# A change to a kernel

A Trainium2 kernel in Tile for eight cores. Each change is traced through the code before it is run; then its result is given, and at the end why.

## The inputs

From the reference program:

~~~python
kernel_name = 'mk_vit_tower_d1_tok_img1024_r4_37e685'
~~~

The reference program's inputs, by name, type and shape, before any split over the cores:

~~~text
x: bfloat16 [64, 3, 96, 96]
L0_tok_W: bfloat16 [256, 768]
L0_tok_b: bfloat16 [256]
L0_tok_cls_token: bfloat16 [1, 1, 256]
L0_tok_pos_enc: bfloat16 [1, 37, 256]
L0_attn_time_mix_k: bfloat16 [256]
L0_attn_time_mix_v: bfloat16 [256]
L0_attn_time_mix_r: bfloat16 [256]
L0_attn_time_decay: bfloat16 [256]
L0_attn_time_first: bfloat16 [256]
L0_attn_Wk: bfloat16 [256, 256]
L0_attn_Wv: bfloat16 [256, 256]
L0_attn_Wr: bfloat16 [256, 256]
L0_attn_Wo: bfloat16 [256, 256]
L0_attn_ln_w: bfloat16 [256]
L0_attn_ln_b: bfloat16 [256]
L0_ffn_w_gate: bfloat16 [704, 256]
L0_ffn_w_up: bfloat16 [704, 256]
L0_ffn_w_down: bfloat16 [256, 704]
~~~

## The kernel

This version passes the check below. Lines that stand in the diff are not repeated here, as marked.

~~~python
import ml_dtypes
import numpy as np
from concourse import mybir
from concourse.masks import make_identity
BF = mybir.dt.bfloat16
F16 = mybir.dt.float16
F32R = mybir.dt.float32r
F32 = mybir.dt.float32
I32 = mybir.dt.int32
I16 = mybir.dt.int16
ALU = mybir.AluOpType
ACTF = mybir.ActivationFunctionType
AX = mybir.AxisListType
NB = 8
T = 37
NT = NB * T
TP = T + 1
NP = NB * TP
D = 256
TILES = [(0, 128), (128, 128), (256, 40)]
CHUNKS = [(0, 128), (128, 128), (256, 96), (352, 128), (480, 128), (608, 96)]
EPS = 1e-5
NUDGE = 1.0 - 2.0**-22
def input_shard_spec():
    rows4 = ("core_b", "hbm")
    allc = ("core_a", "core_b", "hbm")
    return {
        "x": (allc, None, None, None),
        "L0_attn_Wk": (rows4, "core_a"),
        "L0_attn_Wv": (rows4, "core_a"),
        "L0_attn_Wr": (rows4, "core_a"),
        "L0_attn_Wo": (rows4, "core_a"),
        "L0_attn_time_mix_k": ("core_a",),
        "L0_attn_time_mix_v": ("core_a",),
        "L0_attn_time_mix_r": ("core_a",),
        "L0_ffn_w_gate": (rows4, "core_a"),
        "L0_ffn_w_up": (rows4, "core_a"),
        "L0_ffn_w_down": (allc, None),
    }
def kernel(tc, ins, outs):
    nc = tc.nc
    out = outs[0]
    groups = [list(range(8))]
    onehot_np = np.zeros((39, NT), np.float32)
    for b in range(NB):
        for t in range(T):
# ... lines 47 to 55 stand in the diff
        tc.sbuf_pool(name="wk", bufs=3) as wk,
        tc.psum_pool(name="ps", bufs=1) as ps,
    ):
        mm = lambda name, shape=(128, 2, 512), dt=F32: ps.tile(list(shape), dt, name=name, tag="mm2", bufs=3)
        tp = lambda shape, name, dt=BF: ps.tile(shape, dt, name=name, tag="tp", bufs=2)
        bc = lambda ap, n: ap.unsqueeze(2).broadcast_to([ap.shape[0], ap.shape[1], n])
        w_sb = sb.tile([128, 2, 768], BF, name="w_sb")
        x_sb = sb.tile([96, 3, 768], BF, name="x_sb")
        aw = sb.tile([64, 4, 128], BF, name="aw")
        qw = sb.tile([128, 688], BF, name="qw")
        tmix = sb.tile([128, 3], BF, name="tmix")
        pv = sb.tile([128, 8], BF, name="pv")
        posb = sb.tile([39, D], BF, name="posb")
        onehot = sb.tile([39, NT], BF, name="onehot")
        ident = sb.tile([128, 128], BF, name="ident")
        ident32 = sb.tile([128, 128], F32, name="ident32")
        wmop = sb.tile([128, 512], BF, name="wmop")
        man = tc.manual_schedule(engines={ET.PE, ET.Activation, ET.DVE, ET.Pool, ET.SP})
# ... lines 74 to 105 stand in the diff
        zero = sb.tile([128, NP], F32, name="zero")
        mhalf = sb.tile([128, 2], F32, name="mhalf")
        xqz = sb.tile([128, 2, 168], F32R, name="xqz")
        dsnd = sb.tile([128, 6, 32], BF, name="dsnd")
        nc.vector.memset(xTv[:, :, :, 0:1], 0.0)
        xtv = xtT[:, :, 0:NP].rearrange("p k (b t) -> p k b t", t=TP)
        nc.vector.memset(xtv[:, :, :, 0:1].bitcast(F32), 0.0)
        nc.vector.memset(xtT[:, :, NP : NP + 2].bitcast(F32), 0.0)
        nc.vector.memset(mhalf[:], -0.5)
        nc.vector.memset(zero[:], 0.0)
        def warm(k):
            wt = mm("warm")
            for _ in range(k):
                nc.tensor.matmul(wt[:, 0, :], wmop[:, 0:128], wmop[:], start=True, stop=True)
        qmax = sb.tile([128, 43], F32, name="qmax")
        qsc = sb.tile([128, 43], F32, name="qsc")
        qinv = sb.tile([128, 43], F32, name="qinv")
        qx = sb.tile([128, 43, 16], F32, name="qx")
        qm = sb.tile([128, 43, 16], BF, name="qm")
        qt = sb.tile([128, 43, 16], F32, name="qt")
        wq = sb.tile([128, 512], F32, name="wq")
        wqd = sb.tile([128, 176], BF, name="wqd")
# ... lines 128 to 142 stand in the diff
        mixs = sb.tile([128, 2, 3], F32, name="mixs")
        xcs = []
        def xcopy(c):
            xc = wk.tile([96, 6, 128], BF, name="xc")
            nc.vector.tensor_copy(
                xc.rearrange("p n (q e) -> p n q e", e=16),
                x_sb[:, c, :].rearrange("p (q n e) -> p n q e", q=8, e=16),
            )
            xcs.append(xc)
        def xpart(c):
            xtp = tp([128, 6, 96], "xtp")
            for nw in range(6):
                nc.tensor.transpose(xtp[:, nw, :], xcs[c][:, nw, :], ident[0:96, 0:96])
            src = xtp.rearrange("p w (n h b) -> p h b n w", h=2, b=8)
            for h in range(2):
                dst = xTv[:, 2 * c + h, :, 1:].rearrange("p b (n w) -> p b n w", w=6)
                (nc.vector.tensor_copy if h == 0 else nc.scalar.copy)(dst, src[:, h])
        def wpart(hf):
            wtp = mm("wtp", (128, 2, 1024), BF)
            for f in range(6):
# ... lines 163 to 181 stand in the diff
        nc.vector.tensor_copy(mixs[:, 0, :], tmix[:])
        nc.vector.tensor_scalar(mixs[:, 1, :], tmix[:], -1.0, 1.0, ALU.mult, ALU.add)
        for i in range(3):
            for j in range(2):
                if i < 2:
                    nc.vector.tensor_scalar(asnd[:, 2 * i + j], apt[:, i, :], mixs[:, j, i : i + 1], None, ALU.mult)
# ... lines 188 to 194 stand in the diff
                incs.append(
                    cc.remote_dma_broadcast_einops(
                        arcvs[g][:], asnd[:, lo:hi], remote_sem=cc.sems[g], repeat="R p j f -> S p j R f"
                    )
# ... lines 199 to 210 stand in the diff
        dec = sb.tile([128, 2], F32, name="dec")
        dec2 = sb.tile([128, 2], F32, name="dec2")
        decf = sb.tile([128, 2, NP], F32, name="decf")
        nc.scalar.copy(pvf[:], pv[:, 0:6])
        nc.scalar.activation(first[:], pv[:, 6:8], ACTF.Exp)
        nc.scalar.activation(silu1[:], zero[:, 0:1], ACTF.Silu)
        nc.scalar.activation(dec[:], pvf[:, 4:6], ACTF.Tanh, scale=0.5)
# ... lines 218 to 235 stand in the diff
        rrs = [wk.tile([128, 2], F32, name="rr") for _ in range(3)]
        def stat(i):
            nc.vector.bn_stats(sts[i][0 : TILES[i][1]], hs[i])
        def aggr(i):
            n = TILES[i][1]
# ... lines 241 to 247 stand in the diff
        stat(2)
        aggr(1)
        aggr(2)
        xps = [tp([128, NT], "xps", F32) for _ in range(2)]
        for i, (t0, n) in enumerate(TILES):
            xh = wk.tile([128, 256], F32, name="xh")
            nc.vector.tensor_scalar(xh[0:n], hs[i], mvs[i][0:n, 0:1], rrs[i][0:n, 1:2], ALU.subtract, ALU.mult)
            for k in range(2):
                nc.tensor.transpose(xps[k][:, t0 : t0 + n], xh[0:n, k * 128 : k * 128 + 128], ident32[0:n, 0:n])
            if i < 2:
                warm(1)
# ... lines 259 to 274 stand in the diff
            qsc[:, 0:32].rearrange("p (g j) -> p g j", g=4).unsqueeze(3).broadcast_to([128, 4, 8, 16]),
            ALU.mult,
        )
        fsnd = sb.tile([128, 352], F32R, name="fsnd")
        frcv = sb.tile([128, 8, 352], F32R, name="frcv")
        drcv = sb.tile([128, 8, 6, 32], BF, name="drcv")
        def gather_gate_up():
            fpt = tp([128, 4, 88], "fpt", F32)
            for g in range(4):
                nc.tensor.transpose(fpt[:, g, :], wq[0:88, g * 128 : g * 128 + 128], ident32[0:88, 0:88])
            for g in range(2):
                nc.scalar.copy(
                    fsnd[:, g * 176 : g * 176 + 176].rearrange("p (i j) -> p j i", i=16),
                    fpt[:, 2 * g : 2 * g + 2, :].rearrange("p a b -> p (a b)").rearrange("p (j i) -> p j i", i=16),
                )
        krs, vps = [mm("kr0"), None], None
        zT = sb.tile([128, 2, NT], F32R, name="zT")
        v37 = lambda a: a.rearrange("p (b t) -> p b t", t=TP)[:, :, 0:T]
        for m in range(2):
            if m == 1:
                krs[1] = mm("kr1")
            kr = krs[m]
            for i in range(3):
                if i == 2 and m == 0:
                    vps = mm("vps")
                dst = kr[:, i, 0:NP] if i < 2 else vps[:, m, 0:NP]
                for j in range(2):
                    for k in range(2):
                        nc.tensor.matmul(
                            dst,
                            arv[2 * i + j][:, k, 128 * m : 128 * m + 128],
                            xtT[:, k, 1 - j : 1 - j + NP],
                            start=(j == 0 and k == 0),
                            stop=(j == 1 and k == 1),
                        )
            S = wk.tile([128, NP], F32, name="S")
            nc.vector.tensor_tensor_scan(S[:], decf[:, m, :], kr[:, 0, 0:NP], 0.0, ALU.mult, ALU.add)
            G = wk.tile([128, NP], F32, name="G")
            nc.vector.scalar_tensor_tensor(G[:], S[:], first[:, m : m + 1], kr[:, 0, 0:NP], ALU.mult, ALU.add)
            th = wk.tile([128, NP], F32, name="th")
            nc.scalar.activation(th[:], kr[:, 1, 0:NP], ACTF.Tanh, scale=0.5)
            VR = wk.tile([128, NP], F32, name="VR")
            nc.vector.scalar_tensor_tensor(VR[:], th[:], 1.0, vps[:, m, 0:NP], ALU.add, ALU.mult)
            (nc.gpsimd if m == 0 else nc.vector).tensor_tensor(
# ... lines 319 to 371 stand in the diff
            y = ypss[i]
# ... lines 373 to 379 stand in the diff
                hc[0:n], y.rearrange("p (k j i) -> p k i j", k=2, i=16), ACTF.Identity, bias=mv[0:n, 0:1], scale=-1.0
            )
            ve = wk.tile([128, 1], F32, name="ve2")
            rr = wk.tile([128, 1], F32, name="rr2")
            nc.vector.tensor_scalar(ve[0:n], mv[0:n, 1:2], EPS, None, ALU.add)
# ... lines 385 to 428 stand in the diff
            nc.scalar.copy(h2s[i][0:n], ypss[i])
        def gate_up(i):
            if i < 2:
                gps, ups = mm("gps"), mm("ups")
                n = TILES[i][1]
                for w, dst in ((0, gps), (176, ups)):
                    for s in range(2):
                        for k in range(2):
                            nc.tensor.matmul(
                                dst[0:n, s, 0:352],
                                xqTs[i][:, k, 0:n],
                                frcv_v[:, 2 * s : 2 * s + 2, k, w : w + 176],
                                start=(k == 0),
                                stop=(k == 1),
                            )
                return gps[0:n, :, 0:352], ups[0:n, :, 0:352]
            gu = mm("gu2")
            for a, w in ((0, 0), (1, 176)):
                for s in range(2):
                    for k in range(2):
                        nc.tensor.matmul(
                            gu[0:104, a, 0:352],
                            xqz[:, k, 64 - 64 * s : 168 - 64 * s],
                            frcv_v[:, 2 * s : 2 * s + 2, k, w : w + 176],
                            start=(s == 0 and k == 0),
# ... lines 454 to 461 stand in the diff
            p = n if i < 2 else 104
            B = 2 * H
# ... lines 464 to 552 stand in the diff
            (nc.sync, nc.scalar, nc.sync)[i].dma_start(out=of[t0 : t0 + n], in_=orcvs[i][0:n])
~~~

## The check

Each version is built for the chip and then run in the instruction-level simulator with its race detector on. The run must end, and the outputs must be finite and agree with the reference within bounds. A version can fail by a data race, a semaphore race, a deadlock, NaN or inf, wrong values, a read of memory that it has not written, or a refusal by the build. The simulator fills memory that was never written with NaN and refuses most reads of bytes that still belong to an earlier tile. Tile gives a tile its slot at its first write; tiles of one tag take their slots in the order in which the code first writes them, while other ready work may be reordered; a deadlock over slots is found when the kernel is built.

## Change 1, to the kernel above

~~~diff
--- before.py
+++ after.py
@@ -47,9 +47,6 @@
             onehot_np[t, b * T + t] = 1.0
             onehot_np[37 if t else 38, b * T + t] = 1.0
     onehot_d = nc.inline_tensor(onehot_np.astype(ml_dtypes.bfloat16), name="onehotc")
-    def step(g, times=1):
-        for _ in range(times):
-            next(g, None)
     ET = mybir.EngineType
     with (
         tc.sbuf_pool(name="sb", bufs=1) as sb,
@@ -74,32 +71,36 @@
         man.__enter__()
         nc.vector.memset(qw[64:128, 0:512], 0.0)
         nc.vector.memset(wmop[:], 0.0)
+        make_identity(nc, ident32[:])
+        nc.gpsimd.tensor_copy(ident[:], ident32[:])
         xv = ins["x"].rearrange("b c (g q) w -> c g b (q w)", q=8)
         wv = ins["L0_tok_W"][:, :].rearrange("(h p) f -> h p f", p=128)
-        for i, n in enumerate(("gate", "up")):
-            nc.scalar.dma_start(
+        for c in range(3):
+            nc.sync.dma_start(out=x_sb[:, c, :], in_=xv[c])
+        for hf in range(2):
+            nc.scalar.dma_start(out=w_sb[:, hf, :], in_=wv[hf])
+        for eng, (i, n) in ((nc.scalar, (1, "up")), (nc.gpsimd, (0, "gate"))):
+            eng.dma_start(
                 out=qw[0:88, 256 * i : 256 * i + 256].rearrange("p (g c) -> p g c", g=2),
                 in_=ins["L0_ffn_w_" + n][:, :].rearrange("(g p) c -> p g c", g=2),
             )
-        nc.scalar.dma_start(out=w_sb[:, 0, :], in_=wv[0])
-        for c in range(3):
-            nc.sync.dma_start(out=x_sb[:, c, :], in_=xv[c])
-        nc.sync.dma_start(out=w_sb[:, 1, :], in_=wv[1])
         for i, n in enumerate(("Wk", "Wr", "Wv", "Wo")):
             nc.sync.dma_start(out=aw[:, i, :], in_=ins["L0_attn_" + n][:, :])
         nc.sync.dma_start(out=onehot[:], in_=onehot_d[:, :])
+        for i, n in enumerate("krv"):
+            nc.gpsimd.dma_start(
+                out=tmix[:, i : i + 1], in_=ins["L0_attn_time_mix_" + n][:].rearrange("(p o) -> p o", o=1)
+            )
         nc.gpsimd.dma_start(
             out=qw[:, 512:688], in_=ins["L0_ffn_w_down"][:, :].rearrange("r (P f) -> P r f", P=4)
         )
-        make_identity(nc, ident32[:])
-        nc.gpsimd.tensor_copy(ident[:], ident32[:])
-        for i, n in enumerate("krv"):
-            nc.gpsimd.dma_start(
-                out=tmix[:, i : i + 1], in_=ins["L0_attn_time_mix_" + n][:].rearrange("(p o) -> p o", o=1)
-            )
         nc.gpsimd.dma_start(out=posb[0:37, :], in_=ins["L0_tok_pos_enc"][0])
         nc.gpsimd.dma_start(out=posb[37:38, :], in_=ins["L0_tok_b"][:].rearrange("(o d) -> o d", o=1))
         nc.gpsimd.dma_start(out=posb[38:39, :], in_=ins["L0_tok_cls_token"][0])
+        for i, n in enumerate(("ln_w", "ln_b", "time_decay", "time_first")):
+            nc.gpsimd.dma_start(
+                out=pv[:, 2 * i : 2 * i + 2], in_=ins["L0_attn_" + n][:].rearrange("(k p) -> p k", p=128)
+            )
         xT = sb.tile([128, 6, NT], BF, name="xT")
         xTv = xT.rearrange("p f (b t) -> p f b t", t=T)
         xtT = sb.tile([128, 2, NP + 2], F32R, name="xtT")
@@ -128,15 +129,6 @@
         wd2 = sb.tile([32, 4, 176], BF, name="wd2")
         qwv = qw.rearrange("p (b e) -> p b e", e=16)
         C32 = 2.0**22
-        nc.vector.tensor_reduce(qmax[:], qwv, AX.X, ALU.max, apply_absolute_value=True)
-        nc.vector.tensor_scalar(qsc[:], qmax[:], 1.0 / 6.0, 1e-12, ALU.mult, ALU.max)
-        nc.vector.reciprocal(qinv[:], qsc[:])
-        nc.vector.tensor_scalar(qinv[:], qinv[:], NUDGE, None, ALU.mult)
-        nc.gpsimd.tensor_tensor(qx[:], qwv, bc(qinv[:], 16), ALU.mult)
-        for i, n in enumerate(("ln_w", "ln_b", "time_decay", "time_first")):
-            nc.gpsimd.dma_start(
-                out=pv[:, 2 * i : 2 * i + 2], in_=ins["L0_attn_" + n][:].rearrange("(k p) -> p k", p=128)
-            )
         wT = sb.tile([128, 6, 256], BF, name="wT")
         asnd = sb.tile([128, 7, 64], F32R, name="asnd")
         arcvs = [sb.tile([128, j, 8, 64], F32R, name="arcv%d" % i) for i, j in enumerate((2, 2, 3))]
@@ -163,19 +155,19 @@
                 nc.tensor.transpose(
                     wtp[:, 0, f * 128 : f * 128 + 128], w_sb[:, hf, f * 128 : f * 128 + 128], ident[:]
                 )
-            nc.scalar.copy(
+            (nc.scalar.copy if hf == 0 else nc.vector.tensor_copy)(
                 wT[:, :, hf * 128 : hf * 128 + 128], wtp[:, 0, 0:768].rearrange("p (f d) -> p f d", f=6)
             )
-        warm(8)
+        warm(6)
         xcopy(0)
+        xcopy(1)
         xpart(0)
-        wpart(0)
-        xcopy(1)
         xcopy(2)
         xpart(1)
         xpart(2)
+        wpart(0)
         wpart(1)
-        nc.scalar.activation(qm[:], qx[:], ACTF.Abs, scale=C32)
+        warm(2)
         apt = tp([128, 4, 64], "apt")
         for i in range(4):
             nc.tensor.transpose(apt[:, i, :], aw[:, i, :], ident[0:64, 0:64])
@@ -188,7 +180,10 @@
                 else:
                     nc.scalar.activation(asnd[:, 2 * i + j], apt[:, i, :], ACTF.Copy, scale=mixs[:, j, i : i + 1])
         nc.scalar.activation(asnd[:, 6], apt[:, 3, :], ACTF.Copy, scale=0.5)
-        nc.vector.tensor_scalar(qm[:], qm[:], 1.5 * C32, None, ALU.max)
+        nc.vector.tensor_reduce(qmax[:], qwv, AX.X, ALU.max, apply_absolute_value=True)
+        nc.vector.tensor_scalar(qsc[:], qmax[:], 1.0 / 6.0, 1e-12, ALU.mult, ALU.max)
+        nc.vector.reciprocal(qinv[:], qsc[:])
+        nc.vector.tensor_scalar(qinv[:], qinv[:], NUDGE, None, ALU.mult)
         with tc.collective(replica_groups=groups, shared_outs=[a[:] for a in arcvs], sems=3) as cc:
             incs = []
             for g, (lo, hi) in enumerate(((0, 2), (2, 4), (4, 7))):
@@ -199,12 +194,12 @@
                 )
             for g in range(3):
                 cc.wait_inc(cc.sems[g], incs[g], acquire=[arcvs[g][:]])
+        nc.gpsimd.tensor_tensor(qx[:], qwv, bc(qinv[:], 16), ALU.mult)
         arv = [a[:, j].rearrange("p (k P) f -> p k (P f)", k=2) for a in arcvs for j in range(a.shape[1])]
         G_, D_ = (0, 32), (32, 43)
         def round_fp4(lo, hi):
             nc.gpsimd.tensor_tensor(qt[:, lo:hi], qx[:, lo:hi], qm[:, lo:hi], ALU.add)
             nc.gpsimd.tensor_tensor(qx[:, lo:hi], qt[:, lo:hi], qm[:, lo:hi], ALU.subtract)
-        round_fp4(*G_)
         pvf = sb.tile([128, 6], F32, name="pvf")
         first = sb.tile([128, 2], F32, name="first")
         silu1 = sb.tile([128, 1], F32, name="silu1")
@@ -218,18 +213,16 @@
         nc.scalar.activation(dec2[:], dec[:], ACTF.Copy, scale=0.5, bias=0.5)
         for k in range(2):
             nc.scalar.activation(decf[:, k, :], zero[:], ACTF.Identity, bias=dec2[:, k : k + 1])
+        nc.scalar.activation(qm[:], qx[:], ACTF.Abs, scale=C32)
         hs, ha = [], []
         hpa, hpb = mm("hpa"), mm("hpb")
         for i, (t0, n) in enumerate(TILES):
             hs.append((hpa, hpa, hpb)[i][0:n, i % 2, 0:256])
-        for fs in ((0,), (1,), (2,), (3, 4, 5, 6)):
-            for i, (t0, n) in enumerate(TILES):
-                for f in fs:
-                    if f < 6:
-                        nc.tensor.matmul(hs[i], xT[:, f, t0 : t0 + n], wT[:, f, :], start=(f == 0), stop=False)
-                    else:
-                        nc.tensor.matmul(hs[i], onehot[:, t0 : t0 + n], posb[:], start=False, stop=True)
-        warm(6)
+        for i, (t0, n) in enumerate(TILES):
+            for f in range(6):
+                nc.tensor.matmul(hs[i], xT[:, f, t0 : t0 + n], wT[:, f, :], start=(f == 0), stop=False)
+            nc.tensor.matmul(hs[i], onehot[:, t0 : t0 + n], posb[:], start=False, stop=True)
+        warm(5)
         sts = [wk.tile([128, 6], F32, name="st") for _ in range(3)]
         mvs = [wk.tile([128, 2], F32, name="mv") for _ in range(3)]
         ves = [wk.tile([128, 2], F32, name="ve") for _ in range(3)]
@@ -241,7 +234,8 @@
             mv, ve, rr = mvs[i], ves[i], rrs[i]
             nc.vector.bn_aggr(mv[0:n], sts[i][0:n])
             nc.vector.tensor_scalar(ve[0:n, 1:2], mv[0:n, 1:2], 1.0 + EPS, EPS * EPS, ALU.mult, ALU.add)
-            nc.gpsimd.tensor_tensor(rr[0:n, 1:2], ve[0:n, 1:2], mhalf[0:n, 1:2], ALU.pow)
+            nc.vector.tensor_scalar(ve[0:n, 0:1], mv[0:n, 1:2], EPS, None, ALU.add)
+            nc.gpsimd.tensor_tensor(rr[0:n], ve[0:n], mhalf[0:n], ALU.pow)
         stat(0)
         stat(1)
         aggr(0)
@@ -259,16 +253,16 @@
         xpv = [a.rearrange("p (b t) -> p b t", t=T) for a in xps]
         nc.scalar.activation(xtv[:, 1, :, 1:], xpv[1], ACTF.Identity, bias=pvf[:, 3:4], scale=pvf[:, 1:2])
         nc.vector.tensor_scalar(xtv[:, 0, :, 1:], xpv[0], pvf[:, 0:1], pvf[:, 2:3], ALU.mult, ALU.add)
+        nc.vector.tensor_scalar(qm[:], qm[:], 1.5 * C32, None, ALU.max)
         nc.gpsimd.memset(decf.rearrange("p k (b t) -> p k b t", t=TP)[:, :, :, 0:1], 0.0)
         for i, (t0, n) in enumerate(TILES):
             s1 = wk.tile([128, 2], F32, name="s1")
-            nc.gpsimd.tensor_scalar(ves[i][0:n, 0:1], mvs[i][0:n, 1:2], EPS, None, ALU.add)
-            nc.gpsimd.tensor_tensor(rrs[i][0:n, 0:1], ves[i][0:n, 0:1], mhalf[0:n, 0:1], ALU.pow)
             nc.gpsimd.tensor_scalar(s1[0:n, 0:1], rrs[i][0:n, 0:1], 1.0, None, ALU.add)
             nc.gpsimd.tensor_scalar(s1[0:n, 1:2], mvs[i][0:n, 0:1], rrs[i][0:n, 0:1], -1.0, ALU.mult, ALU.mult)
             hat = wk.tile([128, 256], F32, name="hat")
             nc.scalar.activation(hat[0:n], hs[i], ACTF.Identity, bias=s1[0:n, 1:2], scale=s1[0:n, 0:1])
             ha.append(hat)
+        round_fp4(*G_)
         nc.gpsimd.tensor_tensor(
             wq.rearrange("p (g i j) -> p g j i", g=4, i=16),
             qx[:, 0:32, :].rearrange("p (g j) i -> p g j i", g=4),
@@ -319,53 +313,57 @@
                 zT[:, m, :].rearrange("p (b t) -> p b t", t=T), v37(G), v37(VR), ALU.mult
             )
         gather_gate_up()
-        with tc.collective(replica_groups=groups, shared_outs=[frcv[:], drcv[:]], sems=2) as cc:
-            inc = cc.remote_dma_broadcast_einops(frcv[:], fsnd[:], remote_sem=cc.sems[0], repeat="R p f -> S p R f")
-            round_fp4(*D_)
-            nc.gpsimd.tensor_tensor(
-                wqd.rearrange("p (i j) -> p j i", i=16), qx[:, 32:43, :], bc(qsc[:, 32:43], 16), ALU.mult
-            )
-            for P in range(4):
-                nc.sync.dma_start(out=wd2[:, P, :], in_=wqd[32 * P : 32 * P + 32, :])
-            wd2f = wd2.rearrange("p a b -> p (a b)")
-            nc.gpsimd.memset(dsnd[96:128], 0.0)
-            def down_shard():
-                dpt = tp([128, 6, 32], "dpt")
-                for ch in range(6):
-                    o, n = CHUNKS[ch]
-                    nc.tensor.transpose(dpt[0:n, ch, :], wd2f[:, o : o + n], ident[0:32, 0:32])
-                nc.scalar.copy(dsnd[0:96], dpt[0:96])
-                for s in range(2):
-                    nc.scalar.copy(dsnd[96:128, 3 * s : 3 * s + 2], dpt[96:128, 3 * s : 3 * s + 2])
-            hqs = [sb.tile([128, 736 if i < 2 else 384], BF, name="hq%d" % i) for i in range(3)]
-            nc.gpsimd.memset(xqz[:].bitcast(F32), 0.0)
-            for i in range(3):
-                nc.gpsimd.memset(hqs[i][:, 704 if i < 2 else 352 :], 0.0)
-            ypss = []
-            for i, (t0, n) in enumerate(TILES):
-                if i != 1:
-                    yps = mm("yps")
-                y = yps[0:n, i % 2, 0:256]
-                nc.tensor.matmul(y, ident32[0:n, 0:n], ha[i][0:n], start=True, stop=False)
-                for k in range(2):
-                    nc.tensor.matmul(y, zT[:, k, t0 : t0 + n], arv[6][:, k, :], start=False, stop=(k == 1))
-                ypss.append(y)
-            warm(8)
-            down_shard()
-            warm(6)
-            inc2 = cc.remote_dma_broadcast_einops(
-                drcv.rearrange("p r a b -> p r (a b)"),
-                dsnd.rearrange("p a b -> p (a b)"),
-                remote_sem=cc.sems[1],
-                repeat="R p f -> S p R f",
-            )
-            cc.wait_inc(cc.sems[0], inc, acquire=[frcv[:]])
-            cc.wait_inc(cc.sems[1], inc2, acquire=[drcv[:]])
         frcv_v = frcv.rearrange("p (k P) f -> p P k f", k=2)
-        h2s, xqTs = [None] * 3, [None] * 3
+        ocs = [sb.tile([128, 256], BF, name="oc%d" % i) for i in range(3)]
+        orcvs = [sb.tile([128, 8, 256], BF, name="orcv%d" % i) for i in range(3)]
+        col = tc.collective(
+            replica_groups=groups,
+            shared_outs=[frcv[:], drcv[:]] + [orcvs[i][0 : TILES[i][1]] for i in range(3)],
+            sems=5,
+        )
+        cc = col.__enter__()
+        incs = [cc.remote_dma_broadcast_einops(frcv[:], fsnd[:], remote_sem=cc.sems[0], repeat="R p f -> S p R f")]
+        round_fp4(*D_)
+        nc.gpsimd.tensor_tensor(
+            wqd.rearrange("p (i j) -> p j i", i=16), qx[:, 32:43, :], bc(qsc[:, 32:43], 16), ALU.mult
+        )
+        for P in range(4):
+            nc.sync.dma_start(out=wd2[:, P, :], in_=wqd[32 * P : 32 * P + 32, :])
+        wd2f = wd2.rearrange("p a b -> p (a b)")
+        hqs = [sb.tile([128, 736 if i < 2 else 384], BF, name="hq%d" % i) for i in range(3)]
         r6c = sb.tile([128, 2], F32, name="r6c")
+        nc.gpsimd.memset(dsnd[96:128], 0.0)
+        nc.gpsimd.memset(xqz[:].bitcast(F32), 0.0)
+        for i in range(3):
+            nc.gpsimd.memset(hqs[i][:, 704 if i < 2 else 352 :], 0.0)
         nc.gpsimd.memset(r6c[:, 0:1], 1.0 / 6.0)
         nc.gpsimd.memset(r6c[:, 1:2], -NUDGE)
+        def down_shard():
+            dpt = tp([128, 6, 32], "dpt")
+            for ch in range(6):
+                o, n = CHUNKS[ch]
+                nc.tensor.transpose(dpt[0:n, ch, :], wd2f[:, o : o + n], ident[0:32, 0:32])
+            nc.scalar.copy(dsnd[0:96], dpt[0:96])
+            for s in range(2):
+                nc.scalar.copy(dsnd[96:128, 3 * s : 3 * s + 2], dpt[96:128, 3 * s : 3 * s + 2])
+            incs.append(
+                cc.remote_dma_broadcast_einops(
+                    drcv.rearrange("p r a b -> p r (a b)"),
+                    dsnd.rearrange("p a b -> p (a b)"),
+                    remote_sem=cc.sems[1],
+                    repeat="R p f -> S p R f",
+                )
+            )
+        ypss = []
+        for i, (t0, n) in enumerate(TILES):
+            if i != 1:
+                yps = mm("yps")
+            ypss.append(yps[0:n, i % 2, 0:256])
+            nc.tensor.matmul(ypss[i], ident32[0:n, 0:n], ha[i][0:n], start=True, stop=False)
+        for i, (t0, n) in enumerate(TILES):
+            for k in range(2):
+                nc.tensor.matmul(ypss[i], zT[:, k, t0 : t0 + n], arv[6][:, k, :], start=False, stop=(k == 1))
+        h2s, xqTs = [None] * 3, [None] * 3
         def ln2(i):
             t0, n = TILES[i]
             eng = nc.gpsimd if i == 2 else nc.vector
@@ -373,7 +371,7 @@
             st = wk.tile([128, 6], F32, name="st2")
             mv = wk.tile([128, 2], F32, name="mv2")
             nc.vector.bn_stats(st[0:n], y)
-            yield
+            yield "stats"
             nc.vector.bn_aggr(mv[0:n], st[0:n])
             hc = wk.tile([128, 2, 16, 8], F32, name="hc")
             nc.scalar.activation(
@@ -385,44 +383,45 @@
             nc.gpsimd.tensor_tensor(rr[0:n], ve[0:n], mhalf[0:n, 0:1], ALU.pow)
             r6 = wk.tile([128, 2], F32, name="r6")
             nc.gpsimd.tensor_tensor(r6[0:n], rr[0:n].broadcast_to([n, 2]), r6c[0:n], ALU.mult)
-            yield
+            yield "aggr"
             bm = wk.tile([128, 2, 8], F32, name="bm")
             nc.vector.tensor_reduce(
                 bm[0:n], hc[0:n].rearrange("p k i j -> p k j i"), AX.X, ALU.max, apply_absolute_value=True
             )
-            yield
+            yield "red"
             sc = wk.tile([128, 2, 8], F32, name="sc")
             iv = wk.tile([128, 2, 8], F32, name="iv")
             nc.vector.tensor_scalar(sc[0:n], bm[0:n], r6[0:n, 0:1], 1e-12, ALU.mult, ALU.max)
-            yield
+            yield "sc"
             nc.vector.reciprocal(iv[0:n], sc[0:n])
-            yield
+            yield "rec"
             nc.vector.tensor_scalar(iv[0:n], iv[0:n], r6[0:n, 1:2], None, ALU.mult)
-            yield
+            yield "iv"
             bci = lambda a: a.unsqueeze(2).broadcast_to([n, 2, 16, 8])
             xn = wk.tile([128, 2, 16, 8], F32, name="xn")
             M = wk.tile([128, 2, 16, 8], BF, name="M")
             eng.tensor_tensor(xn[0:n], hc[0:n], bci(iv[0:n]), ALU.mult)
+            yield "xn"
             nc.scalar.activation(M[0:n], xn[0:n], ACTF.Abs, scale=C32)
-            yield
+            yield "abs"
             nc.vector.tensor_scalar(M[0:n], M[0:n], 1.5 * C32, None, ALU.max)
-            yield
+            yield "max"
             eng.tensor_tensor(xn[0:n], xn[0:n], M[0:n], ALU.add)
-            yield
+            yield "add"
             eng.tensor_tensor(xn[0:n], xn[0:n], M[0:n], ALU.subtract)
-            yield
+            yield "sub"
             xq = wk.tile([128, 2, 16, 8], F32, name="xq")
             eng.tensor_tensor(xq[0:n], xn[0:n], bci(sc[0:n]), ALU.mult)
             xqp = tp([128, 2, 128], "xqp", F32)
             for k in range(2):
                 nc.tensor.transpose(xqp[:, k, 0:n], xq[0:n, k].rearrange("p i j -> p (i j)"), ident32[0:n, 0:n])
+            yield "xq"
             if i < 2:
-                xqT = sb.tile([128, 2, 128], F32R, name="xqT_%d" % i)
-                nc.scalar.copy(xqT[:, :, 0:n], xqp[:, :, 0:n])
-                xqTs[i] = xqT
+                xqTs[i] = sb.tile([128, 2, 128], F32R, name="xqT_%d" % i)
+                nc.scalar.copy(xqTs[i][:, :, 0:n], xqp[:, :, 0:n])
             else:
                 nc.scalar.copy(xqz[:, :, 64 : 64 + n], xqp[:, :, 0:n])
-            yield
+            yield "copy"
         def keep_h2(i):
             n = TILES[i][1]
             h2s[i] = sb.tile([128, 256], F32, name="h2_%d" % i)
@@ -454,8 +453,6 @@
                             stop=(s == 1 and k == 1),
                         )
             return gu[0:104, 0:1, 0:352], gu[0:104, 1:2, 0:352]
-        ocs = [sb.tile([128, 256], BF, name="oc%d" % i) for i in range(3)]
-        orcvs = [sb.tile([128, 8, 256], BF, name="orcv%d" % i) for i in range(3)]
         def ffn(i):
             t0, n = TILES[i]
             H = 2 if i < 2 else 1
@@ -464,89 +461,93 @@
             gv, uv = gate_up(i)
             sg = sb.tile([128, H, 352], F32, name="sg%d" % i)
             nc.scalar.activation(sg[0:p], gv, ACTF.Silu)
-            yield
+            yield "gu"
             hh = sb.tile([128, B, 16, 11], F32, name="hh%d" % i)
             nc.vector.tensor_tensor(hh[0:p].rearrange("p (a c) i j -> p a (c i j)", a=H), sg[0:p], uv, ALU.mult)
-            yield
+            yield "hh"
             bm = sb.tile([128, B, 11], F32, name="hbm%d" % i)
             nc.vector.tensor_reduce(
                 bm[0:p], hh[0:p].rearrange("p a i j -> p a j i"), AX.X, ALU.max, apply_absolute_value=True
             )
-            yield
+            yield "red"
             sc = sb.tile([128, B, 11], F32, name="hsc%d" % i)
             iv = sb.tile([128, B, 11], F32, name="hiv%d" % i)
             scb = sb.tile([128, B, 11], BF, name="hscb%d" % i)
             nc.vector.tensor_scalar(sc[0:p], bm[0:p], 1.0 / 6.0, 1e-12, ALU.mult, ALU.max)
-            yield
+            yield "sc"
             nc.vector.reciprocal(iv[0:p], sc[0:p])
             nc.gpsimd.tensor_copy(scb[0:p], sc[0:p])
-            yield
-            bci = lambda a: a.unsqueeze(2).broadcast_to([p, B, 16, 11])
+            yield "rec"
             xn = sb.tile([128, B, 16, 11], F16, name="hxn%d" % i)
             M = sb.tile([128, B, 16, 11], BF, name="hM%d" % i)
-            if i < 2:
-                bx = lambda a, b: iv[0:p, a:b].unsqueeze(2).broadcast_to([p, b - a, 16, 11])
-                nc.gpsimd.tensor_tensor(xn[0:p, 3:4], hh[0:p, 3:4], bx(3, 4), ALU.mult)
-                nc.vector.tensor_tensor(xn[0:p, 0:3], hh[0:p, 0:3], bx(0, 3), ALU.mult)
-            else:
-                nc.gpsimd.tensor_tensor(xn[0:p], hh[0:p], bci(iv[0:p]), ALU.mult)
+            bx = lambda v, a, b: v[0:p, a:b].unsqueeze(2).broadcast_to([p, b - a, 16, 11])
+            cut = 3 if i < 2 else 0
+            nc.gpsimd.tensor_tensor(xn[0:p, cut:B], hh[0:p, cut:B], bx(iv, cut, B), ALU.mult)
+            if cut:
+                nc.vector.tensor_tensor(xn[0:p, 0:cut], hh[0:p, 0:cut], bx(iv, 0, cut), ALU.mult)
+            yield "xn"
             nc.scalar.activation(M[0:p], xn[0:p], ACTF.Abs, scale=512.0)
-            yield
+            yield "abs"
             nc.vector.tensor_scalar(M[0:p], M[0:p], 768.0, None, ALU.max)
-            yield
+            yield "max"
             nc.vector.tensor_tensor(xn[0:p], xn[0:p], M[0:p], ALU.add)
-            yield
+            yield "add"
             nc.vector.tensor_tensor(xn[0:p], xn[0:p], M[0:p], ALU.subtract)
-            yield
+            yield "sub"
             hq = hqs[i]
             hqv = hq[0:p, 0 : B * 176].rearrange("p (a i j) -> p a i j", a=B, i=16)
-            nc.vector.tensor_tensor(hqv, xn[0:p], bci(scb[0:p]), ALU.mult)
+            nc.vector.tensor_tensor(hqv, xn[0:p], bx(scb, 0, B), ALU.mult)
             C = 3 * H
             hqp = tp([128, C, 128], "hqp%d" % i)
             for ch in range(C):
                 o = CHUNKS[ch][0]
                 nc.tensor.transpose(hqp[:, ch, 0:p], hq[0:p, o : o + 128], ident[0:p, 0:p])
+            yield "hq"
             hqT = sb.tile([128, C, 128], BF, name="hqT%d" % i)
             (nc.scalar.copy if i < 2 else nc.vector.tensor_copy)(hqT[:, :, 0:p], hqp[:, :, 0:p])
+            yield "copy"
             d = tp([128, 256], "dps%d" % i, F32)
             nc.tensor.matmul(d[0:n], ident32[0:n, 0:n], h2s[i][0:n], start=True, stop=False)
             for ch in range(6):
                 K = CHUNKS[ch][1]
                 lhs = hqT[0:K, ch, 0:n] if i < 2 else hqT[0:K, ch % 3, 64 * (ch // 3) : 64 * (ch // 3) + n]
                 nc.tensor.matmul(d[0:n], lhs, drcv[0:K, :, ch, :], start=False, stop=(ch == 5))
-            yield
+            yield "down"
             (nc.scalar.copy if i < 2 else nc.vector.tensor_copy)(ocs[i][0:n], d[0:n])
-            yield
-        L = [ln2(i) for i in range(3)]
-        F = [ffn(i) for i in range(3)]
-        A0, A1, A2 = L
-        KEEP = [15, 17, 19]
-        B0, B1, B2 = F
-        order = [
-            A0, A1, A0, A2, A1, A2,
-            A0, A0, A1, A0, A1, A0, A1, A0, A1, A2, A1, A0, A0, A2, A0, A2, A0, A2,
-            A2, B0, A1, A1, A2, A1, A1, B1, A2, A2, A2,
-            B0, B0, B0, B1, B0, B0, B2, B1, B0, B0, B1, B0, B1, B0, B1, B2, B2, B1, B1, B2, B1, B2, B1,
-            B2, B0, B2, B2, B2, B2, B1, B2,
-        ]
-        for k, g in enumerate(order):
-            step(g)
-            if k in KEEP:
-                keep_h2(KEEP.index(k))
-        for g in L + F:
-            assert next(g, None) is None
-        with tc.collective(
-            replica_groups=groups, shared_outs=[orcvs[i][0 : TILES[i][1]] for i in range(3)], sems=3
-        ) as cc:
-            incs = []
-            for i, (t0, n) in enumerate(TILES):
-                incs.append(
-                    cc.remote_dma_broadcast_einops(
-                        orcvs[i][0:n], ocs[i][0:n], remote_sem=cc.sems[i], repeat="R p f -> S p R f"
-                    )
+            incs.append(
+                cc.remote_dma_broadcast_einops(
+                    orcvs[i][0:n], ocs[i][0:n], remote_sem=cc.sems[2 + i], repeat="R p f -> S p R f"
                 )
-            for i, (t0, n) in enumerate(TILES):
-                cc.wait_inc(cc.sems[i], incs[i], acquire=[orcvs[i][0:n]])
+            )
+            yield "oc"
+        lane = {"A%d" % i: ln2(i) for i in range(3)} | {"B%d" % i: ffn(i) for i in range(3)}
+        def go(text):
+            for tok in text.split():
+                g, st = tok.split(".")
+                got = next(lane[g])
+                assert got == st, (tok, got)
+        go("A0.stats A1.stats A0.aggr A2.stats A1.aggr A2.aggr")
+        warm(18)
+        go("A0.red A0.sc A1.red A0.rec A1.sc A0.iv A1.rec A0.xn A0.abs A1.iv A1.xn A1.abs")
+        keep_h2(0)
+        keep_h2(1)
+        go("A2.red A0.max A0.add A2.sc A0.sub A2.rec A0.xq A0.copy A2.iv A2.xn A1.max A1.add")
+        warm(1)
+        go("A2.abs")
+        cc.wait_inc(cc.sems[0], incs[0], acquire=[frcv[:]])
+        go("B0.gu")
+        keep_h2(2)
+        go("A1.sub A1.xq A1.copy A2.max A2.add B1.gu A2.sub A2.xq A2.copy")
+        down_shard()
+        warm(6)
+        go("B0.hh B0.red B0.sc B1.hh B0.rec B0.xn B0.abs B2.gu B1.red B0.max B0.add B1.sc B0.sub B1.rec B0.hq")
+        go("B1.xn B1.abs B0.copy")
+        cc.wait_inc(cc.sems[1], incs[1], acquire=[drcv[:]])
+        go("B0.down B2.hh B2.red B1.max B2.sc B2.rec B2.xn B1.add B1.sub B2.abs B0.oc")
+        go("B1.hq B1.copy B2.max B2.add B2.sub B2.hq B1.down B2.copy B2.down B1.oc B2.oc")
+        for i in range(3):
+            cc.wait_inc(cc.sems[2 + i], incs[2 + i], acquire=[orcvs[i][0 : TILES[i][1]]])
+        col.__exit__(None, None, None)
         man.__exit__(None, None, None)
         of = out.rearrange("b t d -> (b t) d").rearrange("(r n) d -> n r d", r=8)
         for i, (t0, n) in enumerate(TILES):
~~~

### Trace

1. The hunks, in order.
- `step` goes.
- Loads are re-queued: `x_sb` on sync, `w_sb` and "up" on scalar, "gate" on gpsimd. `make_identity`, `tmix` and `pv` move earlier.
- The `qmax`..`qinv` chain moves after the `asnd` writes, and `qx` after the first collective.
- `wpart(0)` moves after the three `xpart`s. `wpart(1)` copies on VectorE. The warm counts change.
- `qm` Abs, its max and `round_fp4(*G_)` move later.
- The `hs` loop nest becomes tile by tile.
- `aggr` computes both columns of `ve` and `rr`.
- Two collectives become one with `sems=5` and five `shared_outs`. `down_shard` and `ffn` now send.
- The y matmuls open all three groups first. `keep_h2` and the waits move into a list of `go` tokens.

2. Could the moved loads leave a reader without a writer? `qw[64:128, 0:512]` is zeroed, then rows 0:88 are loaded for both i=1 and i=0, and columns 512:688 by the third DMA. All precede `tensor_reduce(qmax[:], qwv, ...)`. `pv` is loaded before `pvf` copies it. `tmix` precedes `mixs`, and `ident` precedes the first transpose. Every name has a writer above its reader. The loads do not change shape, so the new queue takes the same access patterns; the gpsimd queue accepts plain copies.

3. Quantiser chain: `qsc`, `qinv`, `qx` (after the first waits), `qm` Abs on ACT, `qm` max on VectorE, `round_fp4(*G_)` on gpsimd, then `wq`. `round_fp4(*D_)` follows inside the collective before `wqd`. Each reader is still below its writer. The values are unchanged.

4. `aggr`: `ve[0:n, 1:2]` and `ve[0:n, 0:1]` are both written before `rr[0:n] = pow(ve[0:n], mhalf[0:n])`. `mhalf` is [128, 2], filled with -0.5. Column 0 is rsqrt(var+EPS), which the removed gpsimd pair used to give; `s1` reads it. All operands are in SBUF, and the removed lines already used gpsimd for this `pow`, so gpsimd is legal.

5. `hs` groups: tile 0 is in `hpa` bank 0, tile 1 in `hpa` bank 1, tile 2 in `hpb` bank 0. Each group runs f=0 with start, then f=1..5, then the onehot with stop. For `ypss`, the new order opens tile 0, then 1, then 2, each with `start=True`, and only then accumulates zT. Does a later start clear an earlier partial sum? The Trainium skill's PSUM page says the first matmul clears bits only in its own 2 KiB bank. One row of `[128, 2, 512]` F32 is 2048 B, so `i % 2` picks different banks, and tile 2 has another tile. The sums survive.

6. Tag `mm2`, three slots. Before the yps tiles, kr0, kr1 and vps have all their reads in the m loop above. yps(0,1) and yps(2) take two, warm(18) the third. `keep_h2(0)` and `keep_h2(1)` release yps(0,1). warm(1) takes a free slot. B0.gu needs gps0 and ups0 while yps(2) is live, because `keep_h2(2)` comes after it: 1+2=3, which fits if any free slot serves. Under strict rotation, one of the two could land on yps(2) and block. The kept code decides: `hpa` and `hpb` stay live until the `hat` activations, yet warm(5), then two warm(1) calls, allocate in between; rotation would put a warm onto `hpa`, whose reader sits behind later PE transposes. So a free slot is what is taken.

7. Onward: B1.gu needs two. Live are gps0 (its Silu was emitted in B0.gu, so released) and ups0; yps(2) is released by `keep_h2(2)`. gps1 and ups1 fit beside ups0. warm(6) after `down_shard` needs one: gps1 has been read by Silu 1, so that slot serves. gu2 comes after B0.hh and B1.hh, which release both ups tiles. No cycle.

8. Tag `tp`, two slots. xqp0, xqp1 and xqp2 are each copied before the next. dpt is copied inside `down_shard`. hqp0 is copied, then dps0 is read by B0.oc before B1.hq. hqp1 is copied; then hqp2 is written at B2.hq, and B1.down takes dps1 while hqp2 is live: two. B2.copy releases hqp2 and B2.down takes dps2 beside dps1. It fits with none spare.

9. Do the tokens match the yields? A0: stats, aggr, red, sc, rec, iv, xn, abs, max, add, sub, xq, copy. A1 splits after abs and after add, in order. A2 has abs alone, then max, add, sub, xq, copy. B0, B1 and B2 each give gu, hh, red, sc, rec, xn, abs, max, add, sub, hq, copy, down, oc, in order across the strings. The asserts hold.

10. Semaphores: `incs[0]` is frcv. `down_shard` appends index 1, then B0.oc, B1.oc and B2.oc append 2, 3 and 4 in that order, each on `cc.sems[2 + i]`. The waits use the same pairs. `incs` is rebound to a new list before the closures run, so they see that list. Each of the five semaphores has one broadcast and one wait.

11. Received data: is any read before its wait? `frcv_v` is first read in B0.gu, just below `wait_inc(cc.sems[0], ..., acquire=[frcv[:]])`. `drcv` is first read in B0.down, below its wait on sems[1]. `orcvs` are read by the output DMAs after their waits. All cores run the same order, and each send precedes its wait, so no core waits for a send that stands behind its own wait.

12. Other inputs of the interleaving: `xqTs[0]`, `xqTs[1]` and `xqz` are filled at A0.copy, A1.copy and A2.copy, before B0.gu, B1.gu and B2.gu. `h2s[0..2]` exist before B0.down. `keep_h2(i)` follows the ln2 stats and `hc` reads of the same y. The `xqz`, `hqs` tail and `dsnd[96:128]` memsets stand above their users. wk tags have at most three live tiles, one per ln2. In ffn, `cut = 3` gives blocks 0:3 and 3:4; `cut = 0` gives 0:2 to gpsimd only. All blocks are written, in SBUF.

13. No printed line still calls `step`. The riskiest new access is the `frcv` read inside the still-open collective, closed by the wait with `acquire=[frcv[:]]` directly above `go("B0.gu")`. The next riskiest is the third mm2 slot at B0.gu, closed by the warm pattern in step 6. No fault was found, so the forecast is that it passes.

Verdict before the run: it passes the check (chance of passing: 77 in 100).

### Result

The version passed the check.

## Why change 1 passed

A near version failed with a data race:

~~~text
concourse.bass_interp.WorkerRaceCondition: Worker process crashed during simulation: 2 (exit code 1), 3 (exit code 1), 4 (exit code 1), 6 (exit code 1), 8 (exit code 1)
Worker 2 raised bass_rust.RaceCondition: Multi-core race on frcv_370: prior op issued by core 1, current op issued by core 1 (detected on core 1)
READ(frcv_370) without proper synchronization with prior op WRITE(frcv_370) that updates collective_3_88 to 2, but this READ only waited on collective_3_88 >= 0.
[cut]
~~~

From that version to this one:

~~~diff
--- before.py
+++ after.py
@@ -534,5 +534,7 @@
         go("A2.red A0.max A0.add A2.sc A0.sub A2.rec A0.xq A0.copy A2.iv A2.xn A1.max A1.add")
         warm(1)
-        go("A2.abs B0.gu")
+        go("A2.abs")
+        cc.wait_inc(cc.sems[0], incs[0], acquire=[frcv[:]])
+        go("B0.gu")
         keep_h2(2)
         go("A1.sub A1.xq A1.copy A2.max A2.add B1.gu A2.sub A2.xq A2.copy")
@@ -540,8 +542,10 @@
         warm(6)
         go("B0.hh B0.red B0.sc B1.hh B0.rec B0.xn B0.abs B2.gu B1.red B0.max B0.add B1.sc B0.sub B1.rec B0.hq")
-        go("B1.xn B1.abs B0.copy B0.down B2.hh B2.red B1.max B2.sc B2.rec B2.xn B1.add B1.sub B2.abs B0.oc")
+        go("B1.xn B1.abs B0.copy")
+        cc.wait_inc(cc.sems[1], incs[1], acquire=[drcv[:]])
+        go("B0.down B2.hh B2.red B1.max B2.sc B2.rec B2.xn B1.add B1.sub B2.abs B0.oc")
         go("B1.hq B1.copy B2.max B2.add B2.sub B2.hq B1.down B2.copy B2.down B1.oc B2.oc")
-        for k, dst in enumerate([frcv[:], drcv[:]] + [orcvs[i][0 : TILES[i][1]] for i in range(3)]):
-            cc.wait_inc(cc.sems[k], incs[k], acquire=[dst])
+        for i in range(3):
+            cc.wait_inc(cc.sems[2 + i], incs[2 + i], acquire=[orcvs[i][0 : TILES[i][1]]])
         col.__exit__(None, None, None)
         man.__exit__(None, None, None)
~~~

The weakest place is the joined collective. Before the change, both `wait_inc` lines for `frcv` and `drcv` stood ahead of every FFN read. Now the FFN is written inside the still-open collective, so each declaration has to be placed by hand.

The settled rule is that `cc.wait_inc`, called as here without `block_collective=True`, runs nothing and holds no engine. It makes this core's later reads and writes of the `acquire=` buffers wait for the count. Its place in the code is therefore the whole protection. `cc.wait_inc(cc.sems[0], incs[0], acquire=[frcv[:]])` stands directly above `go("B0.gu")`, the first reader of `frcv_v`. The `drcv` line stands above `go("B0.down ...")`. The three `orcvs` waits stand above the output DMAs.

The near version declared all five counts in a loop after the last `go`, when every gate, up and down matmul was already written. Its message fits: a READ of `frcv_370` "only waited on collective_3_88 >= 0" against a WRITE that updates it to 2. The reader is likely a gate matmul of `B0.gu`; the message does not name it. The `drcv` reads had the same gap, but the printed part of the message does not report it.

The pass is a simulator result; the chip was not run.

The trace in hindsight. Step 11 decided it: it matched each first read of `frcv_v`, `drcv` and `orcvs` to a wait above it, and step 13 named the `frcv` read as the riskiest access and the wait above `go("B0.gu")` as what closes it. The near version lacks that wait at that place.



Step 6 rested on an inference about slot choice, taken from `hpa`, `hpb` and the `warm` calls. The build's success settles that no slot cycle exists in `mm2` or `tp`. It also shows that the `go` asserts of step 9 hold.

To carry over. When consumers are moved inside an open collective, find the first read of each received buffer in the order the code is written, and check that the `wait_inc` naming that buffer in `acquire=` stands above it; a later one protects nothing already written.
